# A change to a kernel

A Trainium2 kernel in raw Bass. Each change is traced through the code before it is run; then its result is given, and at the end why.

## The inputs

The reference program's inputs, by name, type and shape:

~~~text
x: float32 [32, 128, 128]
ctx_1024: float32 [32, 128, 128]
L0_attn_ddlerp_w: float32 [128, 128]
L0_attn_mix_r: float32 [128]
L0_attn_mix_k: float32 [128]
L0_attn_mix_v: float32 [128]
L0_attn_mix_g: float32 [128]
L0_attn_mix_w: float32 [128]
L0_attn_r_w: float32 [128, 128]
L0_attn_k_w: float32 [128, 128]
L0_attn_v_w: float32 [128, 128]
L0_attn_g_w: float32 [128, 128]
L0_attn_w_w: float32 [128, 128]
L0_attn_out_w: float32 [128, 128]
L0_attn_gn_weight: float32 [128]
L0_attn_gn_bias: float32 [128]
L0_xattn_wq_w: float32 [128, 1024]
L0_xattn_wq_b: float32 [1024]
L0_xattn_wk_w: float32 [128, 1024]
L0_xattn_wk_b: float32 [1024]
L0_xattn_wv_w: float32 [128, 1024]
L0_xattn_wv_b: float32 [1024]
L0_xattn_mk: float32 [1, 128, 1024]
L0_xattn_mv: float32 [1, 128, 1024]
L0_xattn_wo_w: float32 [1024, 128]
L0_xattn_wo_b: float32 [128]
L0_ffn_router_w: float32 [8, 128]
L0_ffn_w1: float32 [8, 512, 128]
L0_ffn_b1: float32 [8, 512]
L0_ffn_w2: float32 [8, 128, 512]
L0_ffn_b2: float32 [8, 128]
L1_attn_mask: int32 [2, 256]
L1_attn_Wq: float32 [128, 128]
L1_attn_Wk: float32 [128, 128]
L1_attn_Wv: float32 [128, 128]
L1_attn_gq: float32 [8]
L1_attn_bq: float32 [8]
L1_attn_gk: float32 [8]
L1_attn_bk: float32 [8]
L1_attn_Wo: float32 [128, 128]
L1_attn_bo: float32 [128]
L1_xattn_W_proj: float32 [128, 128]
L1_xattn_b_proj: float32 [128]
L1_ffn_weight: float32 [128, 128]
L1_ffn_bias: float32 [128]
L1_ffn_delta_w: float32 [128, 4]
L1_ffn_delta_act: float32 [1]
~~~

## The kernel

This version passes the check below. Parts that the changes do not touch are left out, as marked.

~~~python
from contextlib import ExitStack
import concourse.bass as bass
from concourse import mybir
F32 = mybir.dt.float32
F32R = mybir.dt.float32r
BF16 = mybir.dt.bfloat16
U32 = mybir.dt.uint32
I32 = mybir.dt.int32
ALU = mybir.AluOpType
ACT = mybir.ActivationFunctionType
AX = mybir.AxisListType
D = 128
T = 128
SEQS = 32
GS = 4
GROUPS = SEQS // GS
# ... lines 17 to 22 left out
E = 8
# ... lines 24 to 42 left out
SLOTS = 16
UNITS = SLOTS * GROUPS
LAG_PT, LAG_PV, LAG_OT = 2, 3, 4
BANK7 = {"norm": -45, "dd": -44, "v": -36, "r": -35, "k": -33, "w": -32, "g": -24, "o": -15, "og": -10, "out": -9,
         "xt": -7, "cxt": 26, "lg": 27, "cum": 30}
FIRST, LAST = -53, UNITS + 25
HOMES = 6
BLOCKS = [("self", 0), ("self", 1)]
for _g in range(GROUPS - 2):
    BLOCKS += [("local", _g), ("self", _g + 2)]
BLOCKS += [("local", GROUPS - 2), ("local", GROUPS - 1)]
SELF_AT = [8 * BLOCKS.index(("self", _g)) for _g in range(GROUPS)]
LOCAL_AT = [8 * BLOCKS.index(("local", _g)) for _g in range(GROUPS)]
# ... lines 56 to 92 left out
              "e0": -4, "e1": -2, "e2": 0, "e3": 2, "ft_eps0": 15, "ft_nm0": 16}
BANK7_H = ("dxt", "qp", "v", "kt0", "qt0", "kt1", "qt1", "kt2", "qt2", "kt3", "qt3", "e0", "e1", "e2", "e3", "ft", "fmm")
MIDDLE = (("dxt", 1), ("qt0", 1), ("qt2", 1), ("kt3", 1), ("qt3", 1), ("qt1", 2), ("kt3", 2), ("qt3", 2), ("qt1", 3), ("kt2", 3),
          ("qt3", 3), ("e2", 7))
FIRST_H, LAST_H = -2, UNITS_H + 21
def group_at(slot, offset):
    g, r = divmod(slot - offset, SLOTS)
    return g if r == 0 and 0 <= g < GROUPS else None
def self_at(slot, name):
    for g, start in enumerate(SELF_AT):
        offset = SELF[name]
        if g and slot == SELF_BY_SLOT.get(g, {}).get(name, None if offset is None else start + offset):
            return g
    return None
def local_at(slot, name):
    for g, start in enumerate(LOCAL_AT):
        if slot == start + (LOCAL_EDGE if g in (0, GROUPS - 2, GROUPS - 1) else LOCAL)[name]:
            return g
# ... lines 111 to 122 stand in the diff
def uses_of(table, first, last):
    order = {}
    for s in range(first, last):
        for name, offset in table.items():
            if name in CHAIN:
                chain = chain_at(s, name)
                g = chain[0] if chain else None
            else:
                g = group_at(s, offset)
            if g is not None:
                order[name, g] = len(order)
    return order
SEMS = (
    "ld_w", "ld_a", "ld_b", "ld_m", "in_ya0", "in_ya1", "in_ya2", "in_ya3",
    "dve", "su_half", "su_set", "su_act", "su_dve", "su_pe",
    "in_x1", "in_xb", "in_ct0", "in_ct1", "st_r", "st_v", "rep_r0", "rep_r1", "rep_v0", "rep_v1", "st_x",
    "ln_st", "a_mv", "a_ve", "a_rs", "a_xn", "b_mv", "b_ve", "b_rs", "b_xn", "c_mv", "c_ve", "c_rs", "c_xn",
    "b7", "b7_read",
    "a_th", "a_fac", "a_dif", "a_lerp", "a_dec", "a_kv", "a_scan", "a_kr", "a_o", "a_silu", "a_og", "a_xb",
    "b_qp", "b_kp", "b_vp", "b_q", "b_k", "b_v",
    "b_s", "b_max", "b_exp", "b_ri", "b_nd", "b_na", "b_pt", "b_pts", "b_pv", "b_ot", "b_wo", "b_add",
# ... lines 144 to 157 left out
def decoder(nc, d):
    ctx = ExitStack()
    with ctx:
        S = {n: ctx.enter_context(nc.semaphore(n)) for n in SEMS}
        P = ctx.enter_context(nc.psum_tensor("P", [128, 8, 512], F32))
# ... lines 163 to 165 left out
        def sb(name, shape, dt=F32):
            return ctx.enter_context(nc.sbuf_tensor(name, shape, dt))
# ... lines 168 to 180 left out
        slot = sb("slot", [128, 2, SEQS])
# ... lines 182 to 185 left out
        base = sb("base", [128, E])
        ecap = sb("ecap", [128, E])
        zero = sb("zero", [128, 128])
        sel, rank, pos, gate, gated = [sb(n, [128, GS, E]) for n in ("sel", "rank", "pos", "gate", "gated")]
# ... lines 190 to 245 left out
        def ln_heads(dve, k, seqs, src, mv_sem):
            before = st_steps[0]
            for b in seqs:
                nc.vector.bn_stats(st[:, k, b, :], src[:, b, :]).then_inc(S["ln_st"], 1)
            st_steps[0] += len(seqs)
            for n, b in enumerate(seqs):
                dve.wait_ge(S["ln_st"], before + n + 1)
                nc.vector.bn_aggr(mvs[:, k, b, :], st[:, k, b, :]).then_inc(S[mv_sem], 1)
# ... lines 254 to 292 left out
        def sb_shared(name, words):
            return shared.enter_context(nc.sbuf_tensor(name, [128, words], F32, side="right"))
# ... lines 295 to 300 left out
        def gates(dve, g, half_tanh):
# ... lines 302 to 304 left out
            link(dve, nc.vector.tensor_tensor(gate[:, :, :], sel[:, :, :], rank[:, :, :], ALU.mult))
            link(dve, nc.vector.tensor_tensor(pos[:, :, :], pos[:, :, :], bcast(slot[:, 0, here], 2, E), ALU.is_equal))
# ... lines 307 to 310 left out
        def first_phase():
            own = ExitStack()
            def sb1(name, shape, dt=F32):
                return own.enter_context(nc.sbuf_tensor(name, shape, dt))
# ... lines 315 to 328 left out
            wo = sb1("wo", [128, 8, 128])
# ... lines 330 to 340 left out
            aoT = sb1("aoT", [128, GS, 8, T])
# ... lines 342 to 347 left out
            xb = sb1("xb", [128, 3, GS, 128])
            xn = sb1("xn", [128, GS, 128])
            xTb = sb1("xTb", [128, N])
            ctP = sb1("ctP", [128, 2, N])
            lg = sb1("lg", [128, GS, E])
# ... lines 353 to 364 left out
            bank7 = P[:, 7, :]
            def filled(name, g):
                return b7[name, g] + 1
            def rows_of(g, b):
                if g == GROUPS - 1:
                    return mixing[:, (8 + b) * 128:(9 + b) * 128]
                return xnC[:, b, :]
            loads_0 = [
                (ident, d["ident"]), (wA, d["wA"].rearrange("m c e -> c m e")), (mix, d["mix"].rearrange("m c -> c m")),
            ]
            loads_a = [
                (gnw, bcast(d["gn"][0], 0, 128)), (gnb, bcast(d["gn"][1], 0, 128)),
                (wf, d["wf"]), (dlt[:, 0:4], d["delta_w"]), (dlt[:, 4:5], bcast(d["delta_act"], 0, 128)),
                (bqk, d["bqk"].rearrange("m (c p) -> p m c", p=128)), (maskf, d["masks"].rearrange("m q k -> q m k")),
                (wD, d["wD"]), (bias4, bcast(d["bias4"], 0, 128)),
            ]
            loads_b = [
                (wk, d["wk"]), (wq, d["wq"]), (wv, d["wv"]), (bv, bcast(d["bv"], 0, 128)),
                (mkT, d["mkT"].rearrange("(c p) m -> p c m", p=128)),
                (mv, d["mv"]), (wo, d["wo"].rearrange("(c p) n -> p c n", p=128)),
                (mask8, d["mask8"]), (tri8, bcast(d["tri8"], 0, 128)),
                (rw, d["rwT"]), (wDo, d["wDo"]), (wE, d["wE"]),
            ]
            def rows(g):
# ... lines 389 to 394 stand in the diff
                return (g, 2 * (k // 4) + k % 2, k % 4 < 2) if 0 <= g < GROUPS else None
            def v_chunk(s):
                for half, offset in ((0, -5), (1, 3)):
                    for b in range(GS):
                        g = group_at(s, offset + 2 * b)
                        if g is not None:
                            return g, b, half
                return None
            def projected(s):
# ... lines 404 to 412 stand in the diff
                return bcast(d[name].rearrange("(h j) n -> h j n", j=DH)[:, j:j + 4, :].rearrange("h j n -> h (j n)"),
                             1, DH)
            def units_of(t):
                return t.rearrange("p (u f) -> p u f", f=128)
            def sync_program(sp):
                sp.dma_start(x1[:, :, :], d["x"][rows(0)].rearrange("b t c -> t b c")).then_inc(S["in_x1"], 16)
                load(sp, loads_0, "ld_w")
                load(sp, loads_a, "ld_a")
                for s in range(FIRST, LAST):
                    g = group_at(s, -64)
                    if g:
                        sp.wait_ge(S["a_xn"], GS * g)
                        sp.dma_start(x1[:, :, :], d["x"][rows(g)].rearrange("b t c -> t b c"))\
                          .then_inc(S["in_x1"], 16)
                    g = group_at(s, -35)
                    if g is not None:
                        sp.wait_ge(S["b7_read"], filled("v", g))
                        if g:
# ... lines 431 to 459 left out
                    if g is not None:
# ... lines 461 to 463 left out
                        sp.dma_start(xb[:, g % 3, :, :], d["x"][rows(g)].rearrange("b t c -> t b c"))\
# ... lines 465 to 475 left out
                    if g is not None:
                        sp.wait_ge(S["b_add"], 2 * GS * g + 2 * GS)
                        sp.dma_start(xres[rows(g)].rearrange("b t c -> t b c"), xb[:, g % 3, :, :])\
                          .then_inc(S["st_x"], 16)
                    if s == UNITS - 40:
# ... lines 481 to 486 left out
                    if s == UNITS - 24:
                        sp.wait_ge(S["b7"], filled("og", GROUPS - 1))
# ... lines 489 to 497 left out
                    for half, after in ((0, UNITS - 8), (1, UNITS)):
                        if s == after:
                            sp.wait_ge(S["b_s"], after)
                            e0, e1 = half * E // 2, (half + 1) * E // 2
# ... lines 502 to 504 left out
                sp.wait_ge(S["st_x"], 16 * GROUPS)
            def pool_program(pool):
                nc.gpsimd.memset(zero[:, :], 0.0)
                nc.gpsimd.memset(gbs[:, :], 0.0).then_inc(S["m_pad"], 1)
                for s in range(FIRST, LAST + 16):
# ... lines 510 to 526 left out
                        nc.gpsimd.tensor_tensor(dif[:, :], dif[:, :], th[:, :], ALU.mult).then_inc(S["a_dif"], 1)
                        pool.wait_ge(S["a_dif"], 3 * g + 2)
                        nc.gpsimd.tensor_tensor(b3(now_less[:, :]), XS[:, :, 1:T + 1], b3(dif[:, :]), ALU.subtract)\
                          .then_inc(S["a_dif"], 1)
                    g = group_at(s, -53)
                    if g is not None:
                        ln_pow(pool, 0, 0, GS, "a_ve", g + 1, "a_rs")
                    g = group_at(s, -9)
                    if g is not None:
                        ln_pow(pool, 1, 0, GS, "b_ve", g + 1, "b_rs")
                    g = group_at(s, -5)
                    if g is not None:
                        pool.wait_ge(S["b_xn"], GS * g + GS)
                        nc.gpsimd.tensor_tensor(xb[:, g % 3, :, :], xb[:, g % 3, :, :], bcast(bias4[:, 0, :], 1, GS),
                                                ALU.add).then_inc(S["a_xb"], 1)
                    chain = chain_at(s, "eps")
                    if chain:
                        c, g, lo, hi = chain
# ... lines 545 to 568 stand in the diff
                def reached(sem, n):
                    if n:
                        pe.wait_ge(S[sem], n)
                def transposed(src):
                    for b in range(GS):
                        m = nc.tensor.transpose(bank7[:, b * T:(b + 1) * T], src[:, b * T:(b + 1) * T], ident[:, :])
                    m.then_inc(S["b7"], 1)
                def flat(t):
                    return t.rearrange("p b n -> p (b n)")
                pe.wait_ge(S["ld_w"], 16 * len(loads_0))
                for s in range(FIRST, LAST):
                    if s == -23:
                        pe.wait_ge(S["su_dve"], 1)
                        nc.tensor.transpose(P[:, 5, 0:128], wfq, ident[:, :]).then_inc(S["su_pe"], 1)
                    if s == -8:
                        pe.wait_ge(S["ld_b"], 16 * len(loads_b))
                        pe.wait_ge(S["su_act"], 2)
                    if 0 <= s < UNITS:
                        g, hq, b = unit(s)
                        pe.wait_ge(S["b_q"], 8 * g + 2 * hq + 2)
                        pe.wait_ge(S["b_k"], 8 * g + 2 * hq + 2)
                        if s:
                            pe.wait_ge(S["b_exp"], 2 * s - 1)
                        for cc in range(2):
                            for hh in range(2):
                                part, c = slice(64 * hh, 64 * hh + 64), 2 * hq + cc
                                keys = KT[part, c, :].rearrange("p (m k) -> p m k", k=T)[:, b:GS + 1:GS - b, :]
                                m = nc.tensor.matmul(scores(s)[:, hh, cc * KEYS:(cc + 1) * KEYS], QT[part, c, b * T:(b + 1) * T],
                                                     keys, start=True, stop=True)
                        m.then_inc(S["b_s"], 1)
# ... lines 599 to 605 stand in the diff
                            pe.wait_ge(S["b_pts"], 2 * i)
                        for kb in range(2):
                            for h in range(4):
                                k = 4 * kb + h
                                for half in range(2):
                                    part = slice(64 * half, 64 * half + 64)
                                    m = nc.tensor.transpose(P[:, 4 + half, 64 * k:64 * k + 64],
                                                            pr[part, i % 3, h * KEYS + kb * T:h * KEYS + (kb + 1) * T],
                                                            ident[part, part])
                                    if k == 7:
                                        m.then_inc(S["b_pt"], 1)
                    g = group_at(s, BANK7["norm"])
                    if g is not None:
                        bank7_free("norm", g)
                        pe.wait_ge(S["a_xn"], GS * g + GS)
                        transposed(flat(xn[:, :, :]))
                    g = group_at(s, BANK7["dd"])
                    if g is not None:
# ... lines 624 to 659 left out
                    if g is not None:
                        bank7_free("xt", g)
                        pe.wait_ge(S["b_xn"], GS * g + GS)
                        transposed(flat(xn[:, :, :]))
                    chain = chain_at(s, "cxt")
                    if chain:
                        c, g, lo, hi = chain
                        bank7_free("cxt", c)
# ... lines 668 to 671 left out
                    chain = chain_at(s, "lg")
                    if chain:
                        c, g, lo, hi = chain
                        bank7_free("lg", c)
# ... lines 676 to 679 left out
                    chain = chain_at(s, "cum")
                    if chain:
                        c, g, lo, hi = chain
                        bank7_free("cum", c)
# ... lines 684 to 693 left out
                    done = max(0, min(i + 1, UNITS))
                    chunk = qk_chunk(s)
                    if chunk:
# ... lines 697 to 699 left out
                        if keys:
                            pe.wait_ge(S[f"in_ct{g % 2}"], 16 * (g // 2 + 1))
                            nc.tensor.matmul(P[:, 3, :], wk[:, c * 128:(c + 1) * 128], ctP[:, g % 2, :],
                                             start=True, stop=True).then_inc(S["b_kp"], 1)
                            n_k += 1
                        else:
                            pe.wait_ge(S["b7_read"], filled("xt", g))
                            nc.tensor.matmul(P[:, 3, :], wq[:, c * 128:(c + 1) * 128], xTb[:, :],
# ... lines 708 to 710 left out
                    if chunk:
                        g, b, half = chunk
# ... lines 713 to 715 left out
                        reached("b_add", n_wo)
                        pe.wait_ge(S[f"in_ct{g % 2}"], 16 * (g // 2 + 1))
                        nc.tensor.matmul(P[:, 4, :], ctP[:, g % 2, b * T:(b + 1) * T],
                                         wv[:, half * 512:(half + 1) * 512], start=True, stop=True)\
# ... lines 720 to 722 left out
                    if chunk:
                        g, b, half = chunk
                        pe.wait_ge(S["b_pts"], 2 * done - 1)
                        reached("b_v", n_v)
                        reached("b_add", n_wo)
                        pe.wait_ge(S["b_ot"], SLOTS * g + 8 * half + 4 + b + 1)
                        for c in range(4):
                            m = nc.tensor.matmul(P[:, 4, 0:128], aoT[:, b, 4 * half + c, :], wo[:, 4 * half + c, :],
                                                 start=(c == 0), stop=(c == 3))
                        m.then_inc(S["b_wo"], 1)
                        n_wo += 1
                    i = s - LAG_PV
                    if 0 <= i < UNITS:
                        g, hq, b = unit(i)
                        pe.wait_ge(S["b_pts"], 2 * i + 2)
                        pe.wait_ge(S["b_v"], 8 * g + 4 * (hq // 2) + b + 1)
                        if i:
                            pe.wait_ge(S["b_ot"], i)
                        for cc in range(2):
                            for kb in range(2):
                                for hh in range(2):
                                    head = 4 * hq + 2 * cc + hh
                                    src = (V[:, b, :] if kb == 0 else mv[:, :])[:, head * DK:(head + 1) * DK]
                                    h = 2 * hh + cc
                                    m = nc.tensor.matmul(P[64 * hh:64 * hh + 64, 6, cc * T:(cc + 1) * T], src,
# ... lines 748 to 761 stand in the diff
                            act.wait_ge(S["b_wo"], 2 * GS * (g - 1) + 2 * hq + b + 1)
# ... lines 763 to 769 stand in the diff
                            m = nc.scalar.activation(t, t, ACT.Copy, scale=ri[:, i % 3, h:h + 1])
                        m.then_inc(S["b_na"], 1)
                    i = s - LAG_PT
                    if 0 <= i < UNITS:
                        if i >= 2:
                            act.wait_ge(S["b_pv"], i - 1)
                        for half in range(2):
                            act.wait_ge(S["b_pt"], 2 * i + half + 1)
                            nc.scalar.copy(ptS[:, i % 2, :].rearrange("p (k q) -> p k q", q=T)[:, :, 64 * half:64 * half + 64],
                                           P[:, 4 + half, :].rearrange("p (k q) -> p k q", q=64)).then_inc(S["b_pts"], 1)
                    if s == -43:
                        act.wait_ge(S["ld_a"], 16 * len(loads_a))
                        nc.scalar.mul(bqs[:, :], bqk[:, 0, :], DK ** -0.5)
                        nc.scalar.activation(pol[:, :], dlt[:, :], ACT.Tanh, scale=4.0).then_inc(S["su_act"], 1)
                    if s == -22:
                        act.wait_ge(S["su_pe"], 1)
                        nc.scalar.copy(wqT[:, :], P[:, 5, 0:128]).then_inc(S["su_act"], 1)
                    if 0 <= s < UNITS:
# ... lines 788 to 790 left out
                        for h in range(4):
# ... lines 792 to 795 left out
                            if h % 2:
                                e.then_inc(S["b_exp"], 1)
# ... lines 798 to 828 left out
                    if g is not None:
                        got("g", g)
                        act.wait_ge(S["a_dif"], 3 * g + 5 if g + 1 < GROUPS else 3 * g + 3)
# ... lines 832 to 840 left out
                    chain = chain_at(s, "cxt")
                    if chain:
                        c, g, lo, hi = chain
                        got("cxt", c)
                        nc.scalar.copy(tT[:, lo * T:hi * T], bank7[:, lo * T:hi * T]).then_inc(S["b7_read"], 1)
                    chain = chain_at(s, "tanh")
                    if chain:
                        c, g, lo, hi = chain
                        act.wait_ge(S["c_thin"], c + 1)
                        nc.scalar.activation(rank[:, lo:hi, :], lg[:, lo:hi, :], ACT.Tanh).then_inc(S["c_th"], 1)
                    chunk = qk_chunk(s)
                    if chunk:
                        g, c, keys = chunk
                        if keys:
                            act.wait_ge(S["b_kp"], 8 * g + c + 1)
                            nc.scalar.activation(KT[:, c, 0:N], P[:, 3, :], ACT.Identity, bias=bqk[:, 1, c:c + 1])\
                              .then_inc(S["b_k"], 1)
                        else:
                            act.wait_ge(S["b_qp"], 8 * g + c + 1)
                            nc.scalar.activation(QT[:, c, :], P[:, 3, :], ACT.Identity, bias=bqs[:, c:c + 1],
# ... lines 861 to 883 left out
            def vector_program(dve):
                n_read = [0, 0]
# ... lines 886 to 888 left out
                for e in range(E):
                    nc.vector.memset(ecap[:, e:e + 1], float(e * CAP))
                    nc.vector.memset(base[:, e:e + 1], float(e * CAP))
# ... lines 892 to 899 left out
                            nc.vector.tensor_tensor_scan(KV[:, j, :], dec[:, :], KV[:, j, :], 0.0, ALU.mult, ALU.add)\
                              .then_inc(S["a_scan"], 1)
                for s in range(FIRST, LAST):
                    chunk = v_chunk(s - 1)
                    if chunk:
                        g, b, half = chunk
                        part = slice(half * 512, (half + 1) * 512)
                        n_read[0] += 1
                        if n_read[0] == 1:
                            dve.wait_ge(S["ld_b"], 16 * len(loads_b))
                        dve.wait_ge(S["b_vp"], n_read[0])
                        nc.vector.tensor_tensor(V[:, b, part], P[:, 4, :], bv[:, part], ALU.add).then_inc(S["b_v"], 1)
                    chunk = projected(s - 1)
                    if chunk:
                        g, b, half = chunk
                        n_read[1] += 1
                        dve.wait_ge(S["b_wo"], n_read[1])
                        dve.wait_ge(S["a_xb"], g + 1)
# ... lines 918 to 930 stand in the diff
                                m.then_inc(S["b_ri"], 1)
                        m.then_inc(S["b_nd"], 1)
                    chain = chain_at(s, "base")
                    if chain:
                        c, g, lo, hi = chain
                        dve.wait_ge(S["b7"], filled("cum", c))
                        link(dve, nc.vector.tensor_tensor(pos[:, lo:hi, :],
                                                          bank7[:, lo * E:hi * E].rearrange("p (b e) -> p b e", e=E),
                                                          bcast(base[:, :], 1, hi - lo), ALU.add))
                        nc.vector.tensor_tensor(base[:, :], base[:, :], bank7[:, GS * E:GS * E + E], ALU.add)\
                          .then_inc(S["b7_read"], 1)
                        dve.wait_ge(S["b7_read"], filled("cum", c))
                    scan(s - 1, True)
                    if 0 <= s < UNITS:
                        dve.wait_ge(S["b_s"], s + 1)
                        if s >= 3:
                            dve.wait_ge(S["b_exp"], 2 * s - 4)
                        nc.vector.tensor_reduce(nm[:, s % 3, 0:4].rearrange("p (a h) -> p a h", a=2),
# ... lines 949 to 951 left out
                    if g is not None:
                        dve.wait_ge(S["in_x1"], 16 * g + 16)
                        ln_heads(dve, 0, ALL, x1, "a_mv")
                        ln_eps(dve, 0, 0, GS, "a_mv", GS * g + GS, "a_ve")
                    g = group_at(s, -50)
                    if g is not None:
                        if g >= 3:
                            dve.wait_ge(S["b7"], filled("xt", g - 3))
                        ln_tails(dve, 0, ALL, x1, xn, "a_rs", g + 1, "a_xn")
# ... lines 961 to 975 left out
                    for i, (offset, home) in enumerate(((-39, 0), (-38, 1), (-34, 2), (-33, 0), (-32, 1))):
                        g = group_at(s, offset)
                        if g is not None:
# ... lines 979 to 981 left out
                            elif i >= 3:
# ... lines 983 to 1020 left out
                        link(dve, nc.vector.tensor_tensor(b3(on), b3(on), bcast(gnw[:, :], 1, GS), ALU.mult))
                        link(dve, nc.vector.tensor_tensor(b3(on), b3(on), bcast(gnb[:, :], 1, GS), ALU.add))
                        dve.wait_ge(S["a_silu"], g + 1)
                        nc.vector.tensor_tensor(og, on, gs[:, :], ALU.mult).then_inc(S["a_og"], 1)
                    g = group_at(s, -9)
                    if g is not None:
                        home = xb[:, g % 3, :, :]
                        dve.wait_ge(S["in_xb"], 16 * g + 16)
                        dve.wait_ge(S["b7"], filled("out", g))
                        nc.vector.tensor_tensor(home, home, b3(bank7), ALU.add).then_inc(S["b7_read"], 1)
                        dve.wait_ge(S["b7_read"], filled("out", g))
                        ln_heads(dve, 1, ALL, home, "b_mv")
                        ln_eps(dve, 1, 0, GS, "b_mv", GS * g + GS, "b_ve")
                    g = group_at(s, -8)
                    if g is not None:
                        if g + 2 < GROUPS:
                            dve.wait_ge(S["b7"], filled("norm", g + 2))
                        else:
# ... lines 1039 to 1046 stand in the diff
                        c, g, lo, hi = chain
                        ln_eps(dve, 2, lo, hi, "c_mv", GS * g + hi, "c_ve")
                    chain = chain_at(s, "xn")
                    if chain:
                        c, g, lo, hi = chain
                        if 0 < g < GROUPS - 1:
                            dve.wait_ge(S["c_sc"], 16 * 2 * GS * g)
                        dve.wait_ge(S["c_rs"], c + 1)
                        for b in range(lo, hi):
                            nc.vector.tensor_scalar(rows_of(g, b), xb[:, g % 3, b, :], mvs[:, 2, b, 0:1], rstd[:, 2, b:b + 1],
                                                    ALU.subtract, ALU.mult).then_inc(S["c_xn"], 1)
                    chain = chain_at(s, "order")
                    if chain:
                        c, g, lo, hi = chain
                        dve.wait_ge(S["b7_read"], filled("lg", c))
                        other, mine = bcast(lg[:, lo:hi, :], 2, E), bcast(lg[:, lo:hi, :], 3, E)
                        gt, eq = g_gt[:, lo:hi, :, :], g_eq[:, lo:hi, :, :]
                        nc.vector.tensor_tensor(gt, other, mine, ALU.is_gt)
                        link(dve, nc.vector.tensor_tensor(eq, other, mine, ALU.is_equal))
                        link(dve, nc.vector.tensor_tensor(eq, eq, bcast(tri8[:, :, :], 1, hi - lo), ALU.mult))
                    chain = chain_at(s, "sel")
                    if chain:
                        c, g, lo, hi = chain
                        gt, eq = g_gt[:, lo:hi, :, :], g_eq[:, lo:hi, :, :]
                        two, its, part = sel[:, lo:hi, :], lg[:, lo:hi, :], rank[:, lo:hi, :]
# ... lines 1072 to 1079 left out
                    chain = chain_at(s, "slot")
                    if chain:
                        c, g, lo, hi = chain
                        here = slice(GS * g + lo, GS * g + hi)
                        sa, sb_ = slot[:, 0, here], slot[:, 1, here]
                        rank_of, two = pos[:, lo:hi, :], sel[:, lo:hi, :]
                        if c < len(CHAINS) - 1:
                            link(dve, nc.vector.tensor_tensor(rank_of, rank_of, two, ALU.mult))
                            link_all(dve, nc.vector.tensor_reduce(sa, rank_of, AX.X, ALU.max),
                                     nc.vector.tensor_reduce(sb_, rank_of, AX.X, ALU.add))
                            link(dve, nc.vector.tensor_tensor(sb_, sb_, sa, ALU.subtract))
                            nc.vector.tensor_copy(slot_in[:, :, here], slot[:, :, here]).then_inc(S["c_pos"], 1)
                        else:
                            link_all(dve, nc.vector.tensor_tensor(rank_of, rank_of, two, ALU.mult),
                                     nc.vector.tensor_copy(endf[:, 0:E], base[:, :]),
                                     nc.vector.tensor_scalar(endf[:, E:E + 1], base[:, E - 1:E], float(T), None, ALU.add),
                                     nc.vector.tensor_tensor(cnt[:, :], base[:, :], ecap[:, :], ALU.subtract))
                            nc.vector.tensor_copy(ends[:, :], endf[:, :]).then_inc(S["m_tab"], 1)
                            link_all(dve, nc.vector.tensor_reduce(sa, rank_of, AX.X, ALU.max),
                                     nc.vector.tensor_reduce(sb_, rank_of, AX.X, ALU.add),
                                     nc.vector.tensor_scalar(cnt[:, :], cnt[:, :], float(T - 1), None, ALU.add))
                            link_all(dve, nc.vector.tensor_tensor(sb_, sb_, sa, ALU.subtract),
                                     nc.vector.tensor_copy(cnti[:, :], cnt[:, :]))
# ... lines 1103 to 1112 stand in the diff
                        link(dve, nc.vector.tensor_reduce(tile_at, tile_mine, AX.X, ALU.add))
                    for j in range(DH):
                        g = group_at(s, -31 + 2 * j)
                        if g is not None and s <= 0:
                            dve.wait_ge(S["b7_read"], filled("k", g))
                            dve.wait_ge(S[f"rep_v{j // 4}"], 16 * g + 16)
                            nc.vector.tensor_tensor(KV[:, j, :], KV[:, j, :], kk[:, :], ALU.mult).then_inc(S["a_kv"], 1)
                    scan(s, False)
                    for j in range(DH):
                        g = group_at(s, -30 + 2 * j)
                        if g is not None and s <= 0:
                            dve.wait_ge(S["a_scan"], DH * g + j + 1)
                            dve.wait_ge(S[f"rep_r{j // 4}"], 16 * g + 16)
                            nc.vector.tensor_tensor(KV[:, j, :], KV[:, j, :], R8[:, j, :], ALU.mult).then_inc(S["a_kr"], 1)
                        if g is not None and j:
                            dve.wait_ge(S["a_kr"], DH * g + j + 1)
                            m = nc.vector.tensor_tensor(KV[:, j, :], KV[:, j - 1, :], KV[:, j, :], ALU.add)
                            if j == DH - 1:
# ... lines 1131 to 1133 left out
                    chain = chain_at(s, "lg")
                    if chain:
                        c, g, lo, hi = chain
                        dve.wait_ge(S["b7"], filled("lg", c))
                        nc.vector.tensor_copy(lg[:, lo:hi, :], bank7[:, lo * E:hi * E].rearrange("p (b e) -> p b e", e=E))\
# ... lines 1139 to 1142 left out
        def homes_of_groups():
            def sb_home(name, shape):
                return ctx.enter_context(nc.sbuf_tensor(name, shape, F32))
# ... lines 1146 to 1149 left out
        def second_phase(homes):
            own = ExitStack()
            def sb2(name, shape, dt=F32):
                return own.enter_context(nc.sbuf_tensor(name, shape, dt))
            w1, w2, b1, b2 = r8_w1, kt_w2[:, 0:E * F], mixing[:, 0:E * D], mixing[:, 8 * N:8 * N + E * D]
            qS, kS, vD, xb, ya, yb, xnD, xTd, qkv, qkq, hn3 = homes
# ... lines 1156 to 1177 left out
            def front_bank(n):
                return P[:, 4 + n % 2, :]
# ... lines 1180 to 1183 left out
            def sync_program(sp):
# ... lines 1185 to 1190 left out
                sp.wait_ge(S["c_sc"], 16 * 2 * GS * GROUPS)
                for t in range(TILES + LOADS + 2):
# ... lines 1193 to 1200 left out
                    if 0 <= g < HOMES and not other_tile:
                        sp.dma_start(xb[:, g, :, :], xres[GS * g:GS * g + GS].rearrange("b t c -> t b c"))\
# ... lines 1203 to 1208 left out
            def pool_program(pool):
# ... lines 1210 to 1222 left out
                for t in range(TILES):
# ... lines 1224 to 1243 left out
                    if t == FRONT["bias"]:
                        pool.wait_ge(S["d_xn"], GS)
                        nc.gpsimd.tensor_tensor(xb[:, 0], xb[:, 0], bcast(bias4[:, 1, :], 1, GS), ALU.add)\
# ... lines 1247 to 1251 left out
            def tensor_program(pe):
                def transposed(t):
# ... lines 1254 to 1256 left out
                    nc.tensor.transpose(P[:, t % 2, 0:128], xt[:, t % LOADS, :], ident[:, :]).then_inc(S["m_xt"], 1)
                def up(t):
# ... lines 1259 to 1262 left out
                    for c in range(FC):
                        m = nc.tensor.matmul(P[:, 2 + t % 2, c * 128:(c + 1) * 128], w1t[:, t % 3, c * 128:(c + 1) * 128],
                                             xT[:, t % 3, :], start=True, stop=True)
                    m.then_inc(S["m_up"], 1)
                def front(name, b):
# ... lines 1268 to 1275 left out
                    elif name in ("qk", "v"):
# ... lines 1277 to 1288 left out
                def down(t, e):
# ... lines 1290 to 1292 left out
                    for c in range(FC):
                        m = nc.tensor.matmul(P[:, 6 + t % 2, 0:128], hT[:, t % 3, c, :], w2[:, bass.ds(e + c * 128, 128)],
# ... lines 1295 to 1297 left out
                nc.tensor.transpose(P[0:3, 7, 0:128], vals[:, :], ident[:, :]).then_inc(S["m_turn"], 1)
# ... lines 1299 to 1316 left out
            def scalar_program(act):
# ... lines 1318 to 1321 left out
                def front(name, b):
# ... lines 1323 to 1328 left out
                    elif name == "qk":
                        m = nc.scalar.copy(qkv[:, 0, 2 * b:2 * b + 2, :].rearrange("p b n -> p (b n)"), bank)
                    elif name == "v":
                        act.wait_ge(S["m_pad"], 8)
                        m = nc.scalar.copy(vD[:, 0, :, :, 0:DH], bank.rearrange("p (b h c) -> p b h c", b=GS, c=DH))
                    elif name == "kt":
# ... lines 1335 to 1344 left out
                for t in range(TILES):
# ... lines 1346 to 1348 left out
                    for c in range(FC):
                        m = nc.scalar.activation(hT[:, t % 3, c, :], P[:, 2 + t % 2, c * 128:(c + 1) * 128], ACT.Gelu,
# ... lines 1351 to 1356 left out
                    for k in range(2):
                        if t == FRONT[f"xn{k}"]:
                            act.wait_ge(S["d_nm"], 1)
                            for b in (2 * k, 2 * k + 1):
                                ln_scale(act, 0, b, xb[:, 0, b, :], xnD[:, b, :], "d_xn")
# ... lines 1362 to 1365 left out
            def vector_program(dve):
                dve.wait_ge(S["st_x"], 16 * GROUPS)
# ... lines 1368 to 1391 left out
                nc.vector.tensor_copy(tab[0:3, :], P[0:3, 7, 0:128]).then_inc(S["m_tab"], 1)
                gates(dve, GROUPS - 1, len(CHAINS))
# ... lines 1394 to 1396 left out
                def row_again(k):
                    if k == 0:
                        link(dve, nc.vector.tensor_copy(block_of[:, :, :], slot[:, :, :]))
                        link(dve, nc.vector.tensor_scalar(block_of[:, :, :], block_of[:, :, :], 7, None, ALU.arith_shift_right))
                    elif k == 1:
# ... lines 1402 to 1404 left out
                    elif k < E + 1:
                        link(dve, nc.vector.scalar_tensor_tensor(out=expert_of, in0=block, scalar=float((k - 1) * (CAP // T)),
                                                                 in1=expert_of, op0=ALU.is_ge, op1=ALU.add))
                    elif k == E + 1:
                        link(dve, nc.vector.scalar_tensor_tensor(out=round_of, in0=expert_of, scalar=float(-(CAP // T)), in1=block,
                                                                 op0=ALU.mult, op1=ALU.add))
                    elif k < 2 * E + 2:
# ... lines 1412 to 1416 left out
                    elif k == 2 * E + 2:
                        link(dve, nc.vector.tensor_tensor(before, before, block, ALU.subtract))
                    elif k == 2 * E + 3:
                        link(dve, nc.vector.scalar_tensor_tensor(out=step, in0=before, scalar=float(T), in1=slot[:, :, :],
# ... lines 1421 to 1430 left out
                def sums(g, b):
# ... lines 1432 to 1434 left out
                    for k, (rows_of, gate) in enumerate(((ya, gate_a), (yb, gate_b))):
                        nc.vector.scalar_tensor_tensor(out=xb[:, g, b, :], in0=rows_of[:, b, :], scalar=gate[:, at:at + 1],
                                                       in1=xb[:, g, b, :], op0=ALU.mult, op1=ALU.add)\
                          .then_inc(S["d_cmb"], 1)
                        dve.wait_ge(S["d_cmb"], 2 * at + k + 1)
                def front(t):
                    x0 = xb[:, 0, :, :]
# ... lines 1442 to 1446 left out
                    for k in range(2):
                        if t == FRONT[f"stat{k}"]:
                            ln_heads(dve, 0, [2 * k, 2 * k + 1], x0, "d_mv")
# ... lines 1450 to 1470 left out
                def copied(t):
# ... lines 1472 to 1474 left out
                    nc.vector.tensor_copy(xT[:, t % 3, :], P[:, t % 2, 0:128]).then_inc(S["m_xc"], 1)
# ... lines 1476 to 1481 left out
                for t in range(TILES + 2):
                    k = t - 2
                    if k >= 0:
# ... lines 1485 to 1487 left out
                        nc.vector.tensor_tensor(yt[:, k % STORES, :], P[:, 6 + k % 2, 0:128], b2[:, bass.ds(e2.pop(k), D)],
# ... lines 1489 to 1500 left out
        def third_phase(homes):
            own = ExitStack()
            def sb3(name, shape, dt=F32):
                return own.enter_context(nc.sbuf_tensor(name, shape, dt))
            qS, kS, vD, xb, ya, yb, xnD, xTd, qkv, qkq, hn = homes
# ... lines 1506 to 1534 left out
            bank7 = P[:, 7, :]
            scores = P[:, 0:2, :].rearrange("p k (m n) -> p k m n", m=4)
            scoresT = P[:, 2:4, :].rearrange("p k (m n) -> p k m n", m=4)
            qm_bank = P[:, 4, 0:2 * T]
            oT_bank = P[:, 4, 2 * T:3 * T]
            wo_bank = P[:, 4, 3 * T:4 * T]
            pv_bank = P[:, 5, 0:2 * T]
            qk_bank = P[:, 5, 2 * T:4 * T]
            turned = P[:, 6, :]
# ... lines 1544 to 1547 left out
            def home(g):
                return xb[:, g % HOMES, :, :]
# ... lines 1550 to 1562 left out
            def sync_program(sp):
# ... lines 1564 to 1596 left out
                for k in range(2):
                    sp.wait_ge(S[f"st_o{k}"], 16 * (GROUPS // 2))
            def pool_program(pool):
                for s in range(FIRST_H, LAST_H):
# ... lines 1601 to 1612 left out
                    if 0 <= u < UNITS_H:
                        pool.wait_ge(S["h_exp"], u + 1)
                        e = et[:, u % 4, :, :, :].rearrange("p k m q -> p (k m) q")
                        if unit(u)[0]:
                            nc.gpsimd.affine_select(e[:, :, 64:T], e[:, :, 64:T], [[0, 8], [-1, 64]], ALU.is_ge, 0.0,
                                                    base=0, channel_multiplier=1)
                            nc.gpsimd.affine_select(e[:, :, 0:64], e[:, :, 0:64], [[0, 8], [1, 64]], ALU.is_ge, 0.0,
                                                    base=64, channel_multiplier=-1).then_inc(S["h_sel"], 1)
                        else:
                            nc.gpsimd.affine_select(e, e, [[0, 8], [1, T]], ALU.is_ge, 0.0, base=0,
# ... lines 1623 to 1657 left out
            def tensor_program(pe):
# ... lines 1659 to 1700 left out
                for s in range(FIRST_H, LAST_H):
# ... lines 1702 to 1714 left out
                    if 0 <= s < UNITS_H:
# ... lines 1716 to 1720 left out
                        for k in range(2):
                            nc.tensor.matmul(P[:, k, :], identb[:, :], bcast(maskb[:, local, :], 1, 4),
# ... lines 1723 to 1726 left out
                        elif g:
# ... lines 1728 to 1745 left out
                    if 0 <= u < UNITS_H:
# ... lines 1747 to 1754 left out
                        elif g:
# ... lines 1756 to 1801 left out
                    if g is not None:
                        bank7_free("qp", g)
                        pe.wait_ge(S["h7_read"], filled("dxt", g))
                        for b in range(GS):
                            m = nc.tensor.matmul(P[:, 7 - b // 2, b % 2 * 256:b % 2 * 256 + 256], xTd[:, b * T:(b + 1) * T],
# ... lines 1807 to 1833 left out
            def scalar_program(act):
# ... lines 1835 to 1873 left out
                for s in range(FIRST_H, LAST_H):
# ... lines 1875 to 1960 left out
                    for k in range(2):
                        g = self_at(s, f"xn{k}")
# ... lines 1963 to 1976 left out
            def vector_program(dve):
# ... lines 1978 to 1980 left out
                for s in range(FIRST_H, LAST_H):
# ... lines 1982 to 2039 left out
                    for b in range(GS):
                        g = local_at(s, f"e_stat{b}")
                        if g is not None:
                            ln_heads(dve, 1, [b], home(g), "e_mv")
                            ln_eps(dve, 1, b, b + 1, "e_mv", GS * g + b + 1, "e_ve")
                    for b in range(GS):
                        g = local_at(s, f"ft_stat{b}")
                        if g is not None:
                            ln_heads(dve, 2, [b], home(g), "f_mv")
# ... lines 2049 to 2065 left out
                    for k in range(2):
                        g = self_at(s, f"stat{k}")
                        if g is not None:
                            dve.wait_ge(S["d_cmb"], 2 * (GS * g + 2 * k + 2))
                            ln_heads(dve, 0, [2 * k, 2 * k + 1], home(g), "d_mv")
# ... lines 2071 to 2131 left out
def kernel(**inputs):
# ... lines 2133 to 2143 left out
    arrays = {
# ... lines 2145 to 2153 left out
        "mkT": tr(i["L0_xattn_mk"][0]), "mv": i["L0_xattn_mv"][0], "wo": i["L0_xattn_wo_w"],
# ... lines 2155 to 2175 left out
~~~

## The check

Each version is built for the chip and then run in the instruction-level simulator with its race detector on. The run must end, and the outputs must be finite and agree with the reference within bounds. A version can fail by a data race, a semaphore race, a deadlock, NaN or inf, wrong values, a read of memory that it has not written, or a refusal by the build. The simulator fills memory that was never written with NaN and refuses most reads of bytes that still belong to an earlier tile.

## Change 1, to the kernel above

~~~diff
--- before.py
+++ after.py
@@ -111,12 +111,20 @@
     return None
 CHAINS = [(_g, 0, GS) for _g in range(GROUPS - 1)] + [(GROUPS - 1, 0, GS // 2), (GROUPS - 1, GS // 2, GS)]
 CHAIN = {"eps": 24, "xn": 25, "cxt": 26, "lg": 27, "order": 28, "sel": 29, "tanh": 30, "cum": 30, "base": 31, "slot": 32}
-CHAIN_FIRST_HALF = {"eps": 20, "xn": 20, "cxt": 23, "lg": 24, "order": 25, "sel": 26, "tanh": 27, "cum": 26, "base": 27,
-                    "slot": 27}
-CHAIN_SECOND_HALF = {**CHAIN, "xn": 26}
+CHAIN_LAST_BUT_ONE = {**CHAIN, "sel": 28, "tanh": 29, "cum": 29, "base": 30, "slot": 30}
+CHAIN_FIRST_HALF = {"eps": 17, "xn": 18, "cxt": 18, "lg": 19, "order": 20, "sel": 21, "tanh": 21, "cum": 22, "base": 23,
+                    "slot": 23}
+CHAIN_SECOND_HALF = {"eps": 22, "xn": 23, "cxt": 23, "lg": 24, "order": 25, "sel": 25, "tanh": 25, "cum": 26, "base": 26,
+                     "slot": 26}
+SCATTERED_LATE = (126, 127, 129, 130)
+LAST_SUMS = (126, 128, 131, 131)
+LAST_ADDS = (127, 129, 133, 134)
 def chain_at(slot, name):
     for c, (g, lo, hi) in enumerate(CHAINS):
-        steps = CHAIN if hi - lo == GS else (CHAIN_SECOND_HALF if lo else CHAIN_FIRST_HALF)
+        if hi - lo < GS:
+            steps = CHAIN_SECOND_HALF if lo else CHAIN_FIRST_HALF
+        else:
+            steps = CHAIN_LAST_BUT_ONE if g == GROUPS - 2 else CHAIN
         if slot == SLOTS * g + steps[name]:
             return c, g, lo, hi
     return None
@@ -389,6 +397,8 @@
                 return slice(GS * g, GS * g + GS)
             def unit(i):
                 g, u = divmod(i, SLOTS)
+                if g == GROUPS - 1 and u >= 8:
+                    return g, 2 + u % 2, u // 2 - 4
                 return g, u // 4, u % 4
             def qk_chunk(s):
                 g, k = divmod(s + 8, SLOTS)
@@ -404,9 +414,11 @@
                 for half in range(2):
                     for b in range(GS):
                         g = group_at(s, 8 + 8 * half + 2 * b)
-                        if g is not None:
+                        if g is not None and (g < GROUPS - 1 or half == 0):
                             return g, b, half
                 return None
+            def last_sum(b):
+                return P[:, (3, 1, 2, 0)[b], 0:128]
             def scores(i):
                 return P[:, 0:3:2, :] if i % 2 else P[:, 0:2, :]
             def repeated(name, j):
@@ -545,24 +557,32 @@
                         ln_pow(pool, 2, lo, hi, "c_ve", c + 1, "c_rs")
                     for k in range(2 * GS):
                         g = group_at(s, 33 + k // 2)
+                        if g == GROUPS - 2:
+                            g = None
+                        if s in SCATTERED_LATE and k // 2 == SCATTERED_LATE.index(s):
+                            g = GROUPS - 2
                         if g is not None:
                             halved = g == GROUPS - 1
                             h, b = (k // 2 % 2, k // 4 * 2 + k % 2) if halved else divmod(k, GS)
                             at = GS * g + b
                             if s <= UNITS:
                                 pool.wait_ge(S["b_nd"], s)
-                            elif g == GROUPS - 2:
-                                if k // 2 == 1:
-                                    pool.wait_ge(S["b_ot"], UNITS - 1)
-                                elif k // 2 == 2:
-                                    pool.wait_ge(S["b_ot"], UNITS)
-                                elif k // 2 == 3:
-                                    pool.wait_ge(S["b_add"], 2 * UNITS // 4 - 2)
+                            elif g == GROUPS - 2 and k // 2 == 3:
+                                pool.wait_ge(S["b_ot"], UNITS)
                             pool.wait_ge(S["c_pos"], g + 1 + (halved and k // 4))
                             pool.indirect_dma_start(xs, bass.IndirectOffsetOnAxis(slot_in[:, h, at:at + 1], 0),
                                                     rows_of(g, b), None).then_inc(S["c_sc"], 16)
             def tensor_program(pe):
                 n_q = n_k = n_v = n_wo = 0
+                def last_sums(s):
+                    for b in range(GS):
+                        if s == LAST_SUMS[b]:
+                            pe.wait_ge(S["b_ot"], UNITS - 6 + 2 * b)
+                            if b:
+                                pe.wait_ge(S["b_exp"], 2 * UNITS - 2 if b == 1 else 2 * UNITS)
+                            for c in range(4, 8):
+                                m = nc.tensor.matmul(last_sum(b), aoT[:, b, c, :], wo[:, c, :], start=(c == 4), stop=(c == 7))
+                            m.then_inc(S["b_wo"], 1)
                 def bank7_free(name, g):
                     if b7[name, g]:
                         pe.wait_ge(S["b7_read"], b7[name, g])
@@ -599,7 +619,8 @@
                     i = s - LAG_PT
                     if 0 <= i < UNITS:
                         pe.wait_ge(S["b_nd"], i + 1)
-                        pe.wait_ge(S["b_na"], i + 1)
+                        if i < UNITS - 1:
+                            pe.wait_ge(S["b_na"], i + 1)
                         reached("b_v", n_v)
                         reached("b_add", n_wo)
                         if i:
@@ -748,14 +769,16 @@
                                                          ptS[:, i % 2, (kb * 4 + h) * T:(kb * 4 + h + 1) * T],
                                                          start=(kb == 0), stop=(kb == 1))
                         m.then_inc(S["b_pv"], 1)
+                    last_sums(s)
             def scalar_program(act):
                 act.wait_ge(S["su_half"], 1)
                 nc.scalar.activation(rs[:, 0, 0:GS], mhalf[:, :], ACT.Tanh)
                 def got(name, g):
                     act.wait_ge(S["b7"], filled(name, g))
                 for s in range(FIRST, LAST):
-                    i = s - LAG_OT
-                    if 0 <= i < UNITS:
+                    for i in ([s - LAG_OT, s - LAG_OT + 1] if s == UNITS else [s - LAG_OT]):
+                        if not 0 <= i < UNITS or s == UNITS + 1:
+                            continue
                         g, hq, b = unit(i)
                         act.wait_ge(S["b_pv"], i + 1)
                         if g and hq % 2 == 0:
@@ -763,7 +786,7 @@
                         nc.scalar.copy(aoT[:, b, 2 * hq:2 * hq + 2, :],
                                        P[:, 6, 0:256].rearrange("p (c q) -> p c q", c=2)).then_inc(S["b_ot"], 1)
                     i = s - 1
-                    if 0 <= i < UNITS:
+                    if 0 <= i < UNITS - 1:
                         act.wait_ge(S["b_ri"], i + 1)
                         for h in range(2, 4):
                             t = pr[:, i % 3, h * KEYS:(h + 1) * KEYS]
@@ -918,13 +941,22 @@
                         nc.vector.tensor_tensor(xb[:, g % 3, b, :], xb[:, g % 3, b, :], P[:, 4, 0:128], ALU.add)\
                           .then_inc(S["b_add"], 1)
                         dve.wait_ge(S["b_add"], n_read[1])
+                    for b in range(GS):
+                        if s == LAST_ADDS[b]:
+                            g = GROUPS - 1
+                            n_read[1] += 1
+                            dve.wait_ge(S["b_wo"], n_read[1])
+                            nc.vector.tensor_tensor(xb[:, g % 3, b, :], xb[:, g % 3, b, :], last_sum(b), ALU.add)\
+                              .then_inc(S["b_add"], 1)
+                            dve.wait_ge(S["b_add"], n_read[1])
+                            ln_heads(dve, 2, [b], xb[:, g % 3, :, :], "c_mv")
                     i = s - 1
                     if 0 <= i < UNITS:
                         dve.wait_ge(S["b_exp"], 2 * i + 2)
                         if i >= 3:
                             dve.wait_ge(S["b_na"], i - 2)
                         link(dve, nc.vector.reciprocal(ri[:, i % 3, 0:4], rs[:, i % 3, 0:4]))
-                        for h in range(2):
+                        for h in range(2 if i < UNITS - 1 else 4):
                             t = pr[:, i % 3, h * KEYS:(h + 1) * KEYS]
                             m = nc.vector.tensor_scalar(t, t, ri[:, i % 3, h:h + 1], None, ALU.mult)
                             if h == 0:
@@ -1039,8 +1071,8 @@
                             dve.wait_ge(S["b7"], filled("xt", g - 1))
                         ln_tails(dve, 1, ALL, xb[:, g % 3, :, :], xn, "b_rs", g + 1, "b_xn")
                     for b in range(GS):
-                        g = group_at(s, (17 if s > UNITS else 18) + 2 * b)
-                        if g is not None:
+                        g = group_at(s, 18 + 2 * b)
+                        if g is not None and g < GROUPS - 1:
                             ln_heads(dve, 2, [b], xb[:, g % 3, :, :], "c_mv")
                     chain = chain_at(s, "eps")
                     if chain:
@@ -1103,10 +1135,10 @@
                             nc.vector.tensor_copy(slot_in[:, :, here], slot[:, :, here]).then_inc(S["c_pos"], 1)
                             link(dve, nc.vector.tensor_scalar(cnti[:, :], cnti[:, :], 7, None, ALU.arith_shift_right))
                             link(dve, nc.vector.tensor_copy(need[:, :], cnti[:, :]))
-                    g = group_at(s, 33)
-                    if g is not None and g < GROUPS - 1:
+                    g = GROUPS - 2 if s == UNITS - 1 else group_at(s, 33)
+                    if g is not None and g < GROUPS - (1 if s == UNITS - 1 else 2):
                         gates(dve, g, g + 1)
-                    if s == UNITS + 2:
+                    if s == UNITS - 4:
                         link(dve, nc.vector.memset(one, 1.0))
                         link(dve, nc.vector.tensor_tensor_scan(num, one[:, 0:ROUNDS], one[:, 0:ROUNDS], 0.0, ALU.mult, ALU.add))
                         link(dve, nc.vector.tensor_scalar(tile_mine, maskb[:, 0, :], 0.0, None, ALU.is_ge))
~~~

### Trace

**Step 1. Hunks.**
- Chain tables: group 6 gets its own table, the halves of group 7 get new offsets, and SCATTERED_LATE, LAST_SUMS and LAST_ADDS appear. Touches the bank 7 order.
- `unit`: group 7, u>=8 runs batch-major.
- `projected` drops group 7 half 1; `last_sum(b)` names banks 3,1,2,0.
- Pool: group 6 scatters move to slots 126,127,129,130, with two waits gone.
- PE: new `last_sums` (b_ot, b_exp, b_wo); the b_na wait is dropped for unit 127.
- ACT: unit 125's aoT copy moves to slot 128; no b_na work for unit 127.
- DVE: LAST_ADDS blocks; four heads for unit 127; c_mv limited to groups below 7; `gates(6)` at 127; the `one/num/tile_mine` block from 130 to 124.

**Step 2. Slots of the chains.** UNITS=128.
- c=6 (base 96): eps 120, xn 121, cxt 122, lg 123, order and sel 124, tanh and cum 125, base and slot 126.
- c=7 (base 112): eps 129, xn and cxt 130, lg 131, order 132, sel and tanh 133, cum 134, base and slot 135.
- c=8: eps 134, xn and cxt 135, lg 136, order, sel and tanh 137, cum, base and slot 138.

Bank 7 use order is cxt6, lg6, cum6, cxt7, lg7, cum7, cxt8, lg8, cum8. `uses_of` derives its numbers from the same `chain_at`, and the PE code emits cxt, lg, cum in table order. No name falls twice in a slot, so numbers and code agree.

**Step 3. `unit`.** Units 120..127 become (hq,b) = (2,0),(3,0),(2,1),(3,1),(2,2),(3,2),(2,3),(3,3). Unit 121 now needs `b_q` and `b_k` at 56+6+2=64. `qk_chunk` gives k=15 at slot 119, and ACT drains it in its slot 119. That is early enough for slot 121. V: unit 126 asks for b_v 56+4+3+1=64; half 1, b=3 is at slot 121, DVE 122, and PV is at 129. Does the SP load of `kt_w2` after `b_s` 120 hit keys still needed? Units 112..119 are still hq 0 and 1, so that threshold frees the same chunks as before.

**Step 4. aoT.** ACT waits `b_wo` at `2*GS*(g-1)+2*hq+b+1` only for even hq: 53..56 for hq=2. The group 6 half 1 sums are counts 53..56, issued at PE 112..118. The hq=3 unit follows its hq=2 unit with the same b, so the same wait covers it.

**Step 5. `last_sums` banks.** b=0, slot 126, bank 3: its last writer and reader are the QT/KT chunks; PE waited b_q and b_k 64 at unit 121. b_ot 122 covers units 120,121, which are aoT[0, 4..7]. b=1, slot 128, bank 1: the last user is unit 126 (even, banks 0,1); b_exp 254 is both halves of unit 126. b_ot 124 covers 122,123. b=2, bank 2: unit 127 uses banks 0,2; b_exp 256, b_ot 126. b=3, bank 0: b_exp 256, b_ot 128. The max over the scores feeds the exp's bias, so b_exp follows the DVE read. Each bank holds one group with start at c==4, and the Trainium skill's PSUM page says that such a first matmul clears the whole bank's bits in the written quadrants; no other group is open there.

**Step 6. Counts of b_wo and b_add.** Group 7 half 0 goes at 120,122,124,126, making 60 sums. At PE slot 126 count 60 precedes `last_sums` count 61. DVE slot 127 handles projected(126) as 60, then LAST_ADDS as 61. Then 129: 62, 133: 63, 134: 64. PE's `n_wo` stays 60; is a bank 4 guard lost? The late sums do not use bank 4, so 60 is the right guard. SP's store waits for 64, which is reached.

**Step 7. ACT double copy.** At s=128, i=124 and 125; s=129 skips; 130 takes 126; 131 takes 127. Unit 125 waits b_pv 126, PE slot 128. Is that a cycle? Before that PV, PE 128 transposes unit 126: b_nd 127 and b_na 127 come from slot 127, b_pts 252 from ACT 127. PV 125 then needs b_ot 125, which the first of the two copies gives. ACT's slot 128 PT copy is for unit 126 and PV 125 does not need it. The order is feasible. PE 131 waits b_ot 128 from the first ACT work of slot 131, fed by PE 130.

**Step 8. Unit 127 normalisation.** DVE waits b_exp 256, writes all four heads, and puts b_nd on the last. PE slot 129 waits b_nd 128. The ACT branch stops at i<127, so no second writer of `pr` remains and no wait for b_na 128 is printed. `ri` is computed over 0:4 and linked.

**Step 9. Group 7 statistics.** b=0 at 127, b=1 at 129; eps at DVE 129 waits c_mv 28+2=30, placed later in the slot. b=2, b=3 at 133,134; eps 134 waits 32. mvs row 2 of group 6 was last read by xn at 121. Pool eps at 129 comes ahead of its scatters and waits c_ve 8. xn7 at DVE 130 then gets c_rs, and PE 130 its rows. PV 127 sits after cxt7 in PE 130, which does not depend on Pool 130, so Pool's b_ot 128 wait at 130 closes no loop.

**Step 10. Scatters.** Slots 126,127,129,130 emit k=0..7 once each; normal slots 129..132 give None for group 6. Pool 126 waits b_nd 126 and c_pos 7, both DVE 126. The removed waits on b_ot 127 and b_add 62 named nothing the scatter reads: xnC and slot_in are covered by c_pos. Group 7 writes mixing, not xnC. xn6 waits c_sc 768, which is groups 0..5 and nothing more.

**Step 11. Router buffers.** Would lg7 at DVE 131 overwrite what tanh6 (ACT 125) reads? `gates(6, 7)` at 127 lies between; its wait on c_th is among omitted lines, but the argument 7 matches tanh6's count. `gates(6)` reads sel, rank and pos before sel7 at 133 and base7 at 135. order6 and sel6 share slot 124, order first, with the same links between. base7 at DVE 135 reads cum7 before xn8, so PE's cxt8 can proceed.

**Step 12. The block at UNITS-4.** The block writes `one`, `num`, `tile_mine` at DVE 124 instead of 130. It follows sel6 in the slot but now precedes base6, slot6 and gates6. Whether those views share bytes with live buffers is in omitted declarations. No printed line gives an overlap.

**Step 13. Weighing.** No printed line yields a failure. The riskiest new access is the sum for b=3 in bank 0, closed by `pe.wait_ge(S["b_exp"], ... 2 * UNITS)` with b_ot 128. The remaining doubt is the moved block's hidden storage. The forecast is that the version passes.

Verdict before the run: it passes the check (chance of passing: 80 in 100).

### Result

The version passed the check. It also gave the right result on a Trainium2 chip.

## Why change 1 passed

A near version failed with a data race:

~~~text
PsumBankConflict: PSUM bank conflict (core 0): DVE READ(P) and the earlier PE WRITE(P) both use PSUM bank 3, partitions 0-31, and nothing orders them: the earlier instruction is PE instruction #4381 and engine DVE is only synchronized with PE instructions through #4377.
Prior Instruction I-10373 :  PE Matmult out=[dt.float32@P_set+1920:[[4096, 128], [1, 128]]] in=[dt.float32@wo_set+896:[[1024, 128], [1, 128]], dt.float32@aoT_set+3968:[[4096, 128], [1, 128]]] start_tensor_calc=False stop_tensor_calc=True tile_size=(128, 128) tile_position=(0, 0)  update:S[b_wo]++1
[cut]
~~~

From that version to this one:

~~~diff
--- before.py
+++ after.py
@@ -419,5 +419,5 @@
                 return None
             def last_sum(b):
-                return P[:, 3, b * 128:(b + 1) * 128]
+                return P[:, (3, 1, 2, 0)[b], 0:128]
             def scores(i):
                 return P[:, 0:3:2, :] if i % 2 else P[:, 0:2, :]
@@ -579,4 +579,6 @@
                         if s == LAST_SUMS[b]:
                             pe.wait_ge(S["b_ot"], UNITS - 6 + 2 * b)
+                            if b:
+                                pe.wait_ge(S["b_exp"], 2 * UNITS - 2 if b == 1 else 2 * UNITS)
                             for c in range(4, 8):
                                 m = nc.tensor.matmul(last_sum(b), aoT[:, b, c, :], wo[:, c, :], start=(c == 4), stop=(c == 7))
~~~

The weak place is the last two output sums. `LAST_SUMS` puts b=2 and b=3 both in slot 131, while `LAST_ADDS` reads b=2 only in slot 133, so no wait holds b=3's matmuls behind that read.

The near version kept all four sums in bank 3. Its message names the write at `P_set+1920`, which is 3·512+384, with `wo_set+896` and `aoT_set+3968`: b=3, c=7. DVE was synchronized only through #4377, four matmuls earlier, which is the last one of b=2. The read is therefore likely `last_sum(2)`. Disjoint columns do not help: the message and the Trainium skill's PSUM page both judge by bank and partitions.

`return P[:, (3, 1, 2, 0)[b], 0:128]` gives each sum its own bank, so the same overlap is harmless. Banks 1, 2 and 0 are score banks, so the second hunk adds a `b_exp` wait: 254 frees bank 1 after unit 126, and 256 frees banks 0 and 2 after unit 127. The new banks without those waits were not run.

The trace in hindsight. The forecast was right. Step 5 decided it: it gives each sum a bank and recounts `b_exp` 254 and 256 and `b_ot` 122 to 128. It asks only who used each bank before; it never sets DVE's read of b=2 in slot 133 against PE's b=3 matmuls in slot 131, the pair that broke the near version. Its "Each bank holds one group" covers that pair without testing it. Left-out lines carry the `kt_w2` load in step 3, the exp's bias in step 5, the `c_th` wait in step 11 and the storage of the moved block in step 12. The pass raises no fault on those for the checker, and the chip result was right.

To carry over. When partial sums move to other PSUM banks, check for each sum both the bank's last earlier reader and whether the next sum's matmuls can run during this sum's read. Two sums in one bank at different columns still conflict on the same partitions if nothing orders DVE's read of one and PE's matmuls of the other.
